# A change to a kernel

A Trainium2 kernel in Tile. Each change is traced through the code before it is run; then its result is given, and at the end why.

## The inputs

From the reference program:

~~~python
kernel_name = 'mk_adj_preln_d1_adj_768_a9e594'
def setup_inputs(seed: int = 0):
    np.random.seed(seed)
    _w = jnp.asarray
    def _rec_inputs():
        import jax
        import jax.numpy as jnp
        _gk = jax.random.key(seed)
        x = -0.0004039 + 1 * jax.random.normal(jax.random.fold_in(_gk, 1), (128, 64, 768), jnp.float32)
        _a = jax.random.bernoulli(jax.random.fold_in(_gk, 2), 0.0625, (128, 64, 64))
        _a = jnp.logical_or(_a, jnp.swapaxes(_a, -1, -2))
        _a = jnp.logical_or(_a, jnp.eye(64, dtype=bool))
        _af = _a.astype(jnp.float32)
        adj = _af
        return x, adj
    x, adj = _rec_inputs()
    def _L0_gnn_setup():
        import jax, jax.numpy as jnp
        import numpy as np
        B, S, H, L = (32, 512, 768, 2)
        def _layer_norm(z, a, b, eps=0.001):
            mu = jnp.mean(z, axis=-1, keepdims=True)
            sigma = jnp.std(z, axis=-1, keepdims=True, ddof=1)
            return (z - mu) / (sigma + eps) * a + b
        key = jax.random.key(seed)
        ks = jax.random.split(key, 6)
        hidden_state = jax.random.normal(ks[0], (B, S, H), dtype=jnp.float32)
        adjacency_matrix = (jax.random.uniform(ks[1], (B, S, S)) < 0.2).astype(jnp.float32)
        W_left = 0.05 * jax.random.normal(ks[2], (L, H, H), dtype=jnp.float32)
        W_right = 0.05 * jax.random.normal(ks[3], (L, H, H), dtype=jnp.float32)
        W_lin = 0.05 * jax.random.normal(ks[4], (L, H, H), dtype=jnp.float32)
        b_lin = jnp.zeros((L, H), dtype=jnp.float32)
        ln_a = jnp.ones((L, H), dtype=jnp.float32)
        ln_b = jnp.zeros((L, H), dtype=jnp.float32)
        return {'hidden_state': hidden_state, 'adjacency_matrix': adjacency_matrix, 'W_left': W_left, 'W_right': W_right, 'W_lin': W_lin, 'b_lin': b_lin, 'ln_a': ln_a, 'ln_b': ln_b}
    _L0_gnn_all = _L0_gnn_setup()
    _L0_gnn_in = {k: v for k, v in _L0_gnn_all.items() if k in ('W_left', 'W_right', 'W_lin', 'b_lin', 'ln_a', 'ln_b', )}
    del _L0_gnn_all
    return {
        "x": x,
        "adj": adj,
        "L0_gnn_W_left": _L0_gnn_in["W_left"],
        "L0_gnn_W_right": _L0_gnn_in["W_right"],
        "L0_gnn_W_lin": _L0_gnn_in["W_lin"],
        "L0_gnn_b_lin": _L0_gnn_in["b_lin"],
        "L0_gnn_ln_a": _L0_gnn_in["ln_a"],
        "L0_gnn_ln_b": _L0_gnn_in["ln_b"],
    }
~~~

## The kernel

This version passes the check below. Parts that the changes do not touch are left out, as marked.

~~~python
import math
from collections import deque
from contextlib import ExitStack
import concourse.bass as bass
import concourse.tile as tile
from concourse import mybir
from concourse._compat import with_exitstack
from concourse.masks import make_identity
F32 = mybir.dt.float32
I32 = mybir.dt.int32
AF = mybir.ActivationFunctionType
ALU = mybir.AluOpType
@with_exitstack
def kernel_body(
    ctx: ExitStack,
    tc: tile.TileContext,
    x: bass.AP,
    adj2: bass.AP,
    w_left: bass.AP,
    w_right: bass.AP,
    w_lin: bass.AP,
    b_lin: bass.AP,
# ... lines 23 to 25 left out
):
    nc = tc.nc
    B, S, H = x.shape
    L = w_lin.shape[0]
    P = 128
    C = H // P
    HH = H // 2
    K2 = 2
    D = K2 * P
    PAIR = P // S
    Q = 4
    T = Q * P
    TH = T // 2
    NB = B * S // T
    assert L == 2 and PAIR == 2 and C == 3 * K2 and TH == D
    EPS_IN, EPS_LN, EPS_ATT = 1e-5, 1e-3, 1e-10
    ISTEMPER = 1.0 / math.sqrt(H)
    const = ctx.enter_context(tc.tile_pool(name="const", bufs=1))
    wpool = ctx.enter_context(tc.tile_pool(name="weights", bufs=1))
    big = ctx.enter_context(tc.tile_pool(name="big", bufs=2))
    stat = ctx.enter_context(tc.tile_pool(name="stat", bufs=4))
    dram = ctx.enter_context(tc.tile_pool(name="dram", bufs=1, space=bass.MemoryType.DRAM))
    ps_st = ctx.enter_context(tc.tile_pool(name="ps_st", bufs=1, space=bass.MemoryType.PSUM))
    ctx.enter_context(tc.manual_schedule())
    NBB = T // S
    RINGS = 8
# ... lines 52 to 54 left out
    none = [None]
    def put(slot, *fs):
        plan.setdefault(slot, []).extend(fs)
    def put_all(slot, fs, step=1):
        for f in fs:
            if f is not None:
                put(slot, f)
            slot += step
        return slot
    def run(slot):
        if slot in plan:
            for f in plan.pop(slot):
                f()
        elif idle:
            f = idle.popleft()
            if f is not None:
                f()
    SRC = {"l": w_left, "r": w_right, "n": w_lin}
    RAW = {8: (0, 1), 12: (1, 1), 9: (2, 1), 13: (2, 0), 3: (0, 2), 10: (1, 2), 11: (0, 0), 6: (1, 0), 14: (2, 2)}
    W_SUMS = ((5, "+", 8, 12), (9, "+", 9, 8), (8, "+", 8, 13), (0, "+", 5, 13), (4, "+", 3, 10),
# ... lines 75 to 77 left out
    T_SUMS = (("ta", "+", "B0", "B2"), ("u1", "-", "B3", "B2"), ("u2", "-", "u1", "B0"), ("u0", "-", "B5", "B4"),
              ("u3", "-", "B1", "u0"), ("td", "+", "B3", "B4"), ("tb", "-", "B5", "B1"), ("te", "-", "B0", "u3"),
              ("tc", "+", "B1", "u2"), ("tg", "+", "B2", "B4"), ("tf", "+", "B3", "B5"))
    ORDER = ((5, "X", "ta", "+2"), (8, "Z", "u1", "-0+2"), (0, "X", "u2", "+3"), (1, "Y", "u3", "-3"),
# ... lines 82 to 84 left out
    FIRST = {0: ("X", 5), 1: ("Z", 8), 3: ("Y", 1), 5: ("V", 6), 9: ("V", 7), 12: ("V", 13)}
    W = {}
    W_OPS = ((1, 9, "-", 5, 4), (2, 10, "-", 8, 9), (2, 11, "-", 10, 7), (4, 12, "+", 6, 7), (5, 13, "-", 2, 9),
# ... lines 88 to 91 left out
    X_OPS = ((3, 12, "-", 7, 4), (3, 13, "-", 3, 12), (5, 14, "+", 4, 5), (5, 15, "+", 7, 14), (6, 17, "+", 4, 11),
# ... lines 93 to 98 left out
    PRODUCTS = ((1, 4, 1, True, "+0"), (9, 11, 2, True, "+3+7"), (11, 4, 0, True, "-8"), (7, 13, 0, False, "-b"),
# ... lines 100 to 106 left out
    NP = len(PRODUCTS)
    NU = NB // 2
    LAST_X, LAST_W = {}, {}
# ... lines 110 to 117 left out
    RING = [wpool.tile([P, 2, K2, D], F32, name=f"wp{i}") for i in range(RINGS)]
    ROOM = wpool.tile([P, 15 * K2 * D], F32, name="room")
    singles = [RING[(NU * NP + 1 + i) % RINGS][:, n] for i in range(RINGS) for n in range(2)]
    WS = [[dram.tile([P, 2, K2, D], F32, name=f"ws{l}_{i}") for i in range(NP)] for l in range(L)]
    def room(n, m):
        return ROOM[:, n * K2 * D:(n + m) * K2 * D]
    def paced(to, f):
        nc.vector.memset(to, 0.0)
        f()
    def raw_of(l, kind, i, j):
        v = SRC[kind][l].rearrange("(c p) o -> p c o", p=P)
        return v[:, j * K2:(j + 1) * K2, i * D:(i + 1) * D]
    def load_n(l):
        t = W[l, "n"] = [room(s, 1).rearrange("p (c d) -> p c d", c=K2) for s in range(len(ORDER))]
        return [lambda s=s, ij=ij: paced(t[s][:, 0, :1], lambda: nc.sync.dma_start(t[s], raw_of(l, "n", *ij)))
                for s, ij in RAW.items()]
    class Singles:
        def __init__(self, groups):
            self.free = [(n, k, limit, t) for n, (limit, ts) in enumerate(groups) for k, t in enumerate(ts)]
            self.held, self.age = {}, len(groups)
        def take(self, key, last):
            fit = [e for e in self.free if last <= e[2]]
            assert fit, ("no room", key, last)
            e = min(fit, key=lambda e: e[:2])
            self.free.remove(e)
            self.held[key] = e
            return e[3]
        def give(self, key):
            self.age += 1
            _, _, limit, t = self.held.pop(key)
            self.free.append((self.age, 0, limit, t))
        def __getitem__(self, key):
            return self.held[key][3]
    def weight_op(ss, kind, op, eng):
        i, o, sign, a, b = op
        t = ss.take((kind, o), LAST_W[o])
        if sign != "neg":
            added(eng, t, sign, ss[kind, a], ss[kind, b])
        else:
            eng.tensor_scalar_mul(t, ss[kind, a], -1.0)
    def dead(ss, kind, i):
        for n, last in LAST_W.items():
            if last == i:
                ss.give((kind, n))
    def keep_weight(l, ss, kind, i):
        nc.sync.dma_start(WS[l][i][:, "lr".index(kind)], ss[kind, PRODUCTS[i][0]])
    def stream(l, n):
        nc.sync.dma_start(RING[n % RINGS], WS[l][n % NP])
    def centre(l):
        t = W[l, "n"]
        for j in range(3):
            blocks = [s for s, (_, jj) in RAW.items() if jj == j]
            m = stat.tile([P, 3, K2], F32, name="wm", bufs=2)
            mean = stat.tile([P, K2], F32, name="wmm", bufs=2)
            def mean_of(m=m, mean=mean):
                nc.vector.reduce_sum(mean, m.rearrange("p n c -> p c n"), axis=mybir.AxisListType.X)
                nc.vector.tensor_scalar_mul(mean, mean, 1.0 / H)
            idle.extend(none * (4 if j == 0 else 0))
            for n, s in enumerate(blocks):
                idle.append(lambda n=n, s=s, m=m: nc.vector.reduce_sum(m[:, n], t[s], axis=mybir.AxisListType.X))
            idle.append(mean_of)
            for s in blocks:
                idle.append(lambda s=s, mean=mean: nc.vector.tensor_sub(
                    t[s], t[s], mean.unsqueeze(2).to_broadcast([P, K2, D])))
    def added(eng, o, sign, a, b):
        (eng.tensor_add if sign == "+" else eng.tensor_sub)(o, a, b)
    def sums_n(l):
        t = W[l, "n"]
        return [lambda o=o, s=s, a=a, b=b: added(nc.gpsimd, t[o], s, t[a], t[b]) for o, s, a, b in W_SUMS]
    def later(fs, apart):
        for f in fs:
            idle.extend(none * apart)
            idle.append(f)
    HT, TS = {}, {}
    cols = []
    def tokens_of(key):
        ht = HT[key]
        r = {f"B{2 * j + t}": ht[:, j * K2:(j + 1) * K2, t * TH:(t + 1) * TH] for j in range(3) for t in range(2)}
        r.update(TS.get(key, {}))
        return r
    free_ts = deque(range(12))
    held_ts = {}
    def new_ts(key):
        c = held_ts[key] = free_ts.popleft()
        return big.tile([P, K2, TH], F32, name=f"ts{c}", bufs=1)
    def free(key):
        free_ts.append(held_ts.pop(key))
    def sums_t(key, eng=nc.gpsimd):
        ts = TS[key] = {}
        def one(o, s, m, n):
            t = new_ts((key, o))
            b = tokens_of(key)
            added(eng, t, s, b[m], b[n])
            ts[o] = t
        return [lambda x=x: one(*x) for x in T_SUMS]
    def put_sums_t(key, first, step, base):
        fs = sums_t(key)
        put_all(first, fs[:5], step)
        for f, s in zip(fs[5:], (21, 22, 23, 24, 25, 27)):
            put(max(base + s, first + 5 * step), f)
    def tokens(l, U, n):
        if n >= 12:
            return TS[l, U][n]
        j, k = divmod(n, 4)
        return HT[1, l, 2 * U + k // 2][:, j * K2:(j + 1) * K2, k % 2 * TH:(k % 2 + 1) * TH]
    def token_op(l, U, op, eng):
        i, o, sign, a, b = op
        t = new_ts((l, U, o))
        added(eng, t, sign, tokens(l, U, a), tokens(l, U, b))
        TS.setdefault((l, U), {})[o] = t
    AHEAD_X = 4
    SLOTS = 4 * NP
    def put_token_ops(l, U, part):
        count = {}
        for op in X_OPS:
            n = count[op[0]] = count.get(op[0], 0) + 1
            slot = 4 * (op[0] - AHEAD_X) + n - 1
            if (slot < 0) == (part == "before"):
                put(slot + (SLOTS if slot < 0 else 0), lambda op=op: token_op(l, U, op, nc.gpsimd))
    def read(p, to, what, seen, copied=nc.scalar):
        todo = sorted(((int(what[n + 1], 16) in seen, n) for n in range(0, len(what), 2)))
        for old, n in todo:
            sign, o = what[n], int(what[n + 1], 16)
            if not old:
                seen.add(o)
                if copied is nc.vector:
                    nc.vector.tensor_scalar_mul(to(o), p, 1.0 if sign == "+" else -1.0)
                    continue
                nc.scalar.activation(to(o), p, AF.Copy, scale=1.0 if sign == "+" else -1.0)
            else:
                added(nc.vector, to(o), sign, to(o), p)
    def column(name, src):
        t = const.tile([P, C], F32, name=name)
        nc.sync.dma_start(t, src.rearrange("(c p) -> p c", p=P))
        return t
    KEPT = [[dram.tile([P, C, T], F32, name=f"h{l}_{u}") for u in range(NB)] for l in range(L)]
    ROWS = [dram.tile([NBB, S, H], F32, name=f"z_{u}") for u in range(NB)]
    ATT = [[dram.tile([P, Q, S], F32, name=f"att{l}_{u}") for u in range(NB)] for l in range(L)]
    eps_in = const.tile([P, 1], F32, name="eps_in")
    nc.gpsimd.memset(eps_in, EPS_IN)
    floor = const.tile([P, 1], F32, name="floor")
    nc.gpsimd.memset(floor, 1e-30)
    tri = const.tile([P, 2, S], F32, name="tri")
    KEEP = {}
    def constants(pool):
        KEEP["ident"] = pool.tile([P, P], F32, name="ident", bufs=1)
        make_identity(nc, KEEP["ident"])
        diff = pool.tile([P, S], I32, name="diff", bufs=1)
        for h in range(PAIR):
            r = slice(h * S, (h + 1) * S)
            nc.gpsimd.iota(diff[r], pattern=[[-1, S]], base=0, channel_multiplier=1)
        nc.vector.tensor_scalar(tri[:, 0, :], diff, 0.0, None, op0=ALU.is_le)
        nc.vector.tensor_scalar(tri[:, 1, :], diff, 0.0, None, op0=ALU.is_gt)
    def mean_var(mv, halves):
        st = stat.tile([P, 2, 6], F32, name="st", bufs=2)
        for n in range(2):
            nc.vector.bn_stats(st[:, n, :], halves[n])
        nc.vector.bn_aggr(mv, st)
    XR = {}
    turns = deque(range(4))
    def new_ht():
        turns.rotate(-1)
        return big.tile([P, C, T], F32, name=f"ht{turns[-1]}", bufs=1)
    def rows_tile(pool, g):
        if pool is not None:
            return pool.tile([P, 2, H], F32, name="x", bufs=2)
        return room(3 * g, 3).rearrange("p (a h) -> p a h", a=2)
    def blocks_tile(pool):
        if pool is not None:
            return pool.tile([P, H // 32, Q, 32], F32, name="xb", bufs=1)
        return room(6, 6).rearrange("p (b q j) -> p b q j", q=Q, j=32)
    def load_rows(l, u, pool=None):
        XR[l, u] = []
        for g in range(2):
            t = rows_tile(pool, g)
            for a in range(4):
                i = 4 * g + a
                src = x[u * NBB + i] if l == 0 else ROWS[u][i]
                nc.sync.dma_start(t[a * 32:(a + 1) * 32], src.rearrange("(k j) h -> j k h", k=2))
            XR[l, u].extend([t[:, 0, :], t[:, 1, :]])
    def load_h(which, l, u):
        ht = HT[which, l, u] = new_ht()
        nc.sync.dma_start(ht, KEPT[l][u])
    def affine(which, l, u, step=1):
        def part(c0):
            for c in range(c0, c0 + step):
                ht = HT[which, l, u][:, c, :]
                nc.scalar.activation(ht, ht, AF.Relu, bias=cols[1][:, c:c + 1], scale=cols[0][:, c:c + 1])
        return [lambda c=c: part(c) for c in range(0, C if l else 0, step)]
    def transpose_rows(l, u, pool=None):
        xr, todo = XR[l, u], []
        if l == 0:
            mv = stat.tile([P, Q, 2], F32, name="mv0", bufs=2)
            sd = stat.tile([P, Q], F32, name="sd0", bufs=2)
            rs = stat.tile([P, Q], F32, name="rs0", bufs=2)
            nb = stat.tile([P, Q], F32, name="nb0", bufs=2)
            def scale():
                nc.scalar.activation(sd, mv[:, :, 1], AF.Sqrt, bias=eps_in)
                nc.vector.reciprocal(rs, sd)
                nc.vector.scalar_tensor_tensor(nb, mv[:, :, 0], -1.0, rs, op0=ALU.mult, op1=ALU.mult)
            def norm(q):
                nc.scalar.activation(xr[q], xr[q], AF.Relu, bias=nb[:, q:q + 1], scale=rs[:, q:q + 1])
            norms = [lambda q=q: norm(q) for q in range(Q)]
            stats = [lambda q=q: mean_var(mv[:, q, :], [xr[q][:, :HH], xr[q][:, HH:]]) for q in range(Q)]
            for f in stats + none * (4 * (u < 4)) + [scale] + norms:
                todo.extend([f] + none * (u >= 4))
            todo.extend(none * (2 * (u < 4)))
        xb = blocks_tile(pool)
        def store():
            to = KEPT[l][u].rearrange("(b i) c t -> i c b t", b=4)
            for a in range(4):
                nc.sync.dma_start(to[:, :, :, a * P:(a + 1) * P],
                                  xb[a * 32:(a + 1) * 32].rearrange("i (c b) q j -> i c b (q j)", b=4))
        for q in range(Q):
            todo.append(lambda q=q: nc.vector.transpose(
                xb[:, :, q, :], xr[q].rearrange("p (b j) -> p b j", j=32)))
            todo.extend(none * (l or u >= 4))
        todo.append(store)
        return todo
    def places(pool, shapes, names):
        for n in names:
            shape, bufs = shapes[n]
            pool.tile(shape, F32, name=n, bufs=bufs)
    def pass_one(l, aside):
        with (tc.tile_pool(name=f"ps_one{l}", bufs=1, space=bass.MemoryType.PSUM) as ps,
              tc.tile_pool(name=f"one{l}", bufs=2, reuse_waits="tile") as sp):
            ADJ, CHAIN, M, SCORES = {}, {}, {}, {}
            shapes = {"m": ([P, C, NBB, 2, S], 2), "adj": ([P, Q, 2, S], 2), "wm": ([P, Q, 2, S], 2)}
            places(sp, shapes, ("m", "adj", "wm"))
            right = [ps.tile([P, 2 * TH], F32, name=f"right{n}") for n in range(2)]
            both = [ps.tile([P, 2 * TH], F32, name=f"both{n}") for n in range(2)]
            def spare(n):
                return RING[NU * NP % RINGS][:, n].rearrange("p c (q k s) -> p (c q) k s", k=2, s=S)
            def load_adj(u):
                ADJ[u] = spare(0) if u == NB - 1 else sp.tile([P, Q, 2, S], F32, name="adj")
                for h in range(PAIR):
                    nc.sync.dma_start(ADJ[u][h * S:(h + 1) * S].rearrange("p s k i -> p s (k i)"), adj_t[u, h])
                CHAIN[u] = chain(u)
            def softmax(u):
                return [lambda: next(CHAIN[u], None)] * 15
            def masked(u):
                return lambda: next(CHAIN[u])
            def scores(u, bank):
                ht, m = HT[1, l, u], M[u]
                p = SCORES[u] = bank.rearrange("p (q m) -> p q m", q=Q)
                for q in range(Q):
                    for c in range(C):
                        for h in range(PAIR):
                            b = q * PAIR + h
                            mb = m[:, c, b].rearrange("p k j -> p (k j)")
                            for e in (0, 32):
                                nc.tensor.matmul(p[h * S + e:h * S + e + 32, q, e:e + 95],
                                                 ht[:, c, b * S + e:b * S + e + 32], mb[:, e:e + 95],
                                                 start=(c == 0), stop=(c == C - 1))
            def chain(u):
                adj = ADJ[u]
                wm = spare(1) if u == NB - 1 else sp.tile([P, Q, 2, S], F32, name="wm", bufs=2)
# ... lines 375 to 387 left out
                yield
                nc.scalar.activation(v, v, AF.Exp, scale=ISTEMPER)
                yield
                nc.vector.tensor_mul(v, v, adj[:, :, 1, :])
                s = stat.tile([P, Q], F32, name="s", bufs=2)
# ... lines 393 to 397 left out
                yield
                at = flat[:, :Q * S].rearrange("p (g q i) -> p g q i", g=2, q=Q)
                nc.vector.transpose(at.rearrange("p g q i -> p q g i"),
                                    v.rearrange("p q (g j) -> p q g j", g=2))
                to = ATT[l][u].rearrange("(b g j) q (h i) -> b h g j q i", b=2, g=2, h=2)
                for a in range(4):
                    for g in range(2):
                        yield
                        nc.sync.dma_start(to[a // 2, a % 2, g], at[a * 32:(a + 1) * 32, g])
            TURNS = {0: 0, 2: 1}
            HELD = {NP - 1: 1, 0: 2, 1: 3}
            sent = [RINGS - 1 if l else NP + 5]
            def project(U, weights, done):
                bank, seen, late = {}, (set(), set()), []
                for i, (w, t, at, new, what) in enumerate(PRODUCTS):
                    for k in range(2):
                        ns = S - 1 if k and U < NU - 1 else S
                        if new:
                            bank[k, at] = (right[at - 1] if k and at else
                                           ps_st.tile([P, 2 * TH], F32, name="V" if k else "XYZ"[at]))
                        p = bank[k, at][:, :NBB * ns].rearrange("p (g b s) -> p g b s", g=2, s=ns)
                        wk, tk = weights(i, k), tokens(l, U, t)
                        for g in range(2):
                            for c in range(K2):
                                nc.tensor.matmul(p[:, g], wk[:, c, g * P:(g + 1) * P],
                                                 tk[:, c, :].rearrange("p (b s) -> p b s", s=S)[:, :, :ns],
                                                 start=(new and g == c == 0), stop=(c == K2 - 1),
                                                 skip_group_check=True)
                            if g == 0:
                                run(4 * i + 2 * k)
                        late.append((k, p, ns, what))
                        if k and i in TURNS:
                            if U:
                                scores(2 * U - 2 + TURNS[i], both[TURNS[i]])
                            M[2 * U + TURNS[i]] = sp.tile([P, C, NBB, 2, S], F32, name="m", bufs=2)
                        now, late = late[::-1], []
                        for kk, pp, n, todo in now:
                            if any(2 * U + int(o, 16) % 4 // 2 not in M for o in todo[1::2]):
                                late.append((kk, pp, n, todo))
                                continue
                            read(pp, lambda o: M[2 * U + o % 4 // 2][:, o // 4 * K2:(o // 4 + 1) * K2,
                                                                     o % 2 * 4:o % 2 * 4 + 4, kk, :n], todo, seen[kk])
                        run(4 * i + 2 * k + 1)
                    for n, last in LAST_X.items():
                        if last == i and n >= 12:
                            free((l, U, n))
                    done(i)
            def streamed(U):
                def done(i):
                    while sent[0] < min(U * NP + i + RINGS - HELD.get(i, 0), NU * NP):
                        if U and i == 2 and sent[0] == U * NP + RINGS - 2:
                            nc.scalar.copy(RING[sent[0] % RINGS][:, 0, 0, :1], eps_in)
                            stream(l, sent[0])
                        else:
                            stream(l, sent[0])
                        sent[0] += 1
                return (lambda i, k: RING[(U * NP + i) % RINGS][:, k]), done
            def first():
                constants(sp)
                rows = x.rearrange("(n k h) s f -> n k (h s) f", k=Q, h=PAIR)
                ROWS8 = ((0, 0), (0, 2), (1, 1), (1, 3), (0, 1), (0, 3), (1, 0), (1, 2))
# ... lines 459 to 461 left out
                spared = big.tile([P, 4, D], F32, name="bias", bufs=1)
                rest = [spared[:, 2 * n:2 * n + 2].rearrange("p c d -> p (c d)") for n in range(2)]
                rest.append(big.tile([P, K2, TH], F32, name="ts12", bufs=1).rearrange("p c t -> p (c t)"))
                put(SLOTS - 1, lambda: free_ts.append(12))
                ss = Singles(((20, chunks(2)), (23, chunks(3)), (25, early),
                              (NP, [s.rearrange("p (c d) -> p c d", c=K2) for s in rest]
# ... lines 468 to 470 left out
                def load_x(n):
                    nc.sync.dma_start(xs[n], rows[ROWS8[n]])
                def load_raw(n):
                    for kind in "lr":
                        nc.sync.dma_start(ss.take((kind, n), LAST_W[n]), raw_of(0, kind, *divmod(n, 3)))
                def load_more():
                    load_raw(order[0])
                    for n in (2, 3):
                        load_x(n)
                    for n in order[1:5]:
                        load_raw(n)
                    for n in (4, 5):
                        load_x(n)
                    for n in order[5:]:
                        load_raw(n)
                    for n in (6, 7):
                        load_x(n)
                for n in (0, 1):
                    load_x(n)
                warm = stat.tile([P, 1], F32, name="warm", bufs=1)
                nc.scalar.activation(warm, eps_in, AF.Sqrt)
                p = ps_st.tile([P, 2 * TH], F32, name="V")
# ... lines 493 to 495 left out
                mv = stat.tile([P, 8, 2], F32, name="mv8", bufs=1)
                sd, rs, nb = (stat.tile([P, 8], F32, name=n, bufs=1) for n in ("sd8", "rs8", "nb8"))
                hts = [new_ht() for _ in range(2)]
                for n in range(2):
                    HT[1, 0, n] = hts[n]
                def stats(n):
                    mean_var(mv[:, n, :], [xs[n][:, :HH], xs[n][:, HH:]])
                    nc.scalar.activation(sd[:, n:n + 1], mv[:, n, 1:], AF.Sqrt, bias=eps_in)
                def inverse(n):
                    nc.vector.reciprocal(rs[:, n:n + 1], sd[:, n:n + 1])
                    nc.vector.tensor_scalar(nb[:, n:n + 1], mv[:, n, :1], rs[:, n:n + 1], -1.0,
                                            op0=ALU.mult, op1=ALU.mult)
                def norm(n):
                    nc.scalar.activation(xs[n], xs[n], AF.Relu, bias=nb[:, n:n + 1], scale=rs[:, n:n + 1])
                PAIRS = {}
                def turn(n):
                    if n == 1:
                        banks = [ps_st.tile([P, 2 * TH], F32, name="Z"), right[1]]
                    elif n == 3:
                        banks = [ps_st.tile([P, 2 * TH], F32, name="X"), ps_st.tile([P, 2 * TH], F32, name="V")]
                    else:
                        banks = both
                    for m, p in enumerate(banks):
                        for c in range(3):
                            nc.tensor.transpose(p[:, c * P:(c + 1) * P],
                                                xs[n][:, (3 * m + c) * P:(3 * m + c + 1) * P], KEEP["ident"])
                    PAIRS[n] = banks
                def settle(n):
                    blk, q = ROWS8[n]
                    for m, p in enumerate(PAIRS.pop(n)):
                        to = hts[blk][:, 3 * m:3 * m + 3].rearrange("p c (a g s) -> p g c a s", a=4, g=2)
                        to = to[:, q // 2, :, q % 2 * 2:q % 2 * 2 + 2, :]
                        (nc.vector.tensor_copy if m and n < 4 else nc.scalar.copy)(
                            to, p[:, :3 * P].rearrange("p (c a s) -> p c a s", c=3, a=2))
                def weight_ops(i, kind):
                    eng = nc.gpsimd if kind == "r" and i > 1 and i not in (12, 13) else nc.vector
                    return [lambda op=op: weight_op(ss, kind, op, eng) for op in W_OPS if op[0] == i]
                stats(0)
                stats(1)
                inverse(0)
                norm(0)
                inverse(1)
                turn(0)
                norm(1)
                stats(2)
                settle(0)
                turn(1)
                settle(1)
                inverse(2)
                norm(2)
                stats(3)
                inverse(3)
                norm(3)
                for kind in "lr":
                    for f in weight_ops(1, kind):
                        f()
                put(0, lambda: turn(2), lambda: settle(2))
                put(1, lambda: turn(3), lambda: settle(3))
                for i in range(2, NP):
                    fs = weight_ops(i, "l") + weight_ops(i, "r")
                    put_all(max(2, 4 * (i - 1) - 3), fs)
                for n, (s0, s1, s2, s3) in {4: (3, 4, 5, 8), 5: (6, 7, 8, 12), 6: (13, 14, 15, 19),
                                            7: (17, 18, 20, 24)}.items():
                    put(s0, lambda n=n: stats(n))
                    put(s1, lambda n=n: inverse(n))
                    put(s2, lambda n=n: norm(n))
                    put(s3, lambda n=n: turn(n), lambda n=n: settle(n))
                put(3, lambda: load_rows(0, 2))
                count = {}
                for op in X_OPS:
                    n = count[op[0]] = count.get(op[0], 0) + 1
                    put(max(4, 4 * (op[0] - 2)) + n - 1, lambda op=op: token_op(0, 0, op, nc.gpsimd))
                def done(i):
                    for kind in "lr":
                        keep_weight(0, ss, kind, i)
                        dead(ss, kind, i)
                    if i == 25:
                        for n in range(5):
                            stream(0, NP + n)
                return (lambda i, k: ss["lr"[k], PRODUCTS[i][0]]), done
            def chunks(n):
                t = big.tile([P, C, T], F32, name=f"ht{n}", bufs=1)
                return [t[:, c].rearrange("p (c d) -> p c d", c=K2) for c in range(C)]
            weights, done = first() if l == 0 else streamed(0)
            if l == 0:
                put(30, lambda: load_adj(0), lambda: load_adj(1))
                put(29, lambda: cols.extend([column("a_col", ln_a[0]), column("b_col", ln_b[0])]))
            else:
                turns[1], turns[2] = turns[2], turns[1]
                load_rows(l, 2)
                load_adj(0)
                load_adj(1)
                warm = stat.tile([P, 1], F32, name="warm", bufs=1)
                put(8, lambda: nc.scalar.activation(warm, eps_in, AF.Exp))
            for U in range(NU):
                if U:
                    weights, done = streamed(U)
                if l or U:
                    put_token_ops(l, U, "after")
                if l == 0 and U == 1:
                    for n in range(2):
                        put(20 + 6 * n, lambda n=n: nc.sync.dma_start(KEPT[0][n], HT[1, 0, n]))
                if U + 1 < NU:
                    def block(n, slot):
                        u = 2 * U + 2 + n
                        *todo, store = transpose_rows(l, u)
                        slot = put_all(slot, todo)
                        put(slot + 6, store)
                        if u + 1 < NB:
                            put(SLOTS - 4 if U == 0 and l == 0 and n else slot + 7, lambda: load_rows(l, u + 1))
                        slot = max(slot + 15, (92, 103)[n]) if U == 0 and l == 0 else slot + 15
                        put(slot, lambda: load_h(1, l, u))
                        if l:
                            put_all(slot + 20, affine(1, l, u))
                    if l:
                        starts = (6 if U else 20, 48)
                    else:
                        starts = (8, 52) if U else (26, 62)
                    for n, slot in enumerate(starts):
                        put(slot - 1, lambda n=n, slot=slot: block(n, slot))
                    if U:
                        for n in range(2):
                            steps = softmax(2 * U - 2 + n)
                            slot = put_all(20 + 40 * n if l else (34, 76)[n], steps[:6], 2)
                            slot = put_all(slot, steps[6:] + [lambda n=n: load_adj(2 * U + n)])
                            put(slot + 11, masked(2 * U + n))
                    else:
                        for n in range(2):
                            put((40 if l else 106) + 2 * n, masked(n))
                    put_token_ops(l, U + 1, "before")
                else:
                    for n in range(2):
                        put(12 + 28 * n, lambda n=n: load_h(2, l, n))
                        put_all(38 + 28 * n, affine(2, l, n))
                    for n in range(2):
                        steps = softmax(2 * U - 2 + n)
                        put_all(put_all(14 + 28 * n, steps[:6], 2), steps[6:])
                    put(40, lambda: load_adj(2 * U))
                    put(54, masked(2 * U))
                    put(SLOTS - 24, lambda: load_adj(2 * U + 1))
                    put(SLOTS - 10, masked(2 * U + 1))
                    put_sums_t((2, l, 0), 94, 2, 85)
                if U in aside:
# ... lines 639 to 644 left out
            idle.clear()
            AHEAD.append(fresh(l, 0, (0, 1)))
            scores(NB - 2, both[0])
            scores(NB - 1, ps_st.tile([P, 2 * TH], F32, name="Z"))
# ... lines 649 to 652 left out
    rows = {}
    def row(name, src, n0, n1, to):
        rows[name] = to
        nc.sync.dma_start(to, bass.AP(tensor=src.tensor, offset=src.offset + n0, ap=[[0, P], [1, n1 - n0]]))
    def bias(l):
        t = big.tile([P, 4, D], F32, name="bias", bufs=1)
        later([lambda i=i, to=to: paced(t[:, to, :1], lambda: row(f"b{i}", b_lin[l], i * D, (i + 1) * D, t[:, to]))
               for i, to in enumerate((1, 2, 0))], 3)
        bm = stat.tile([P, 3], F32, name="bm", bufs=1)
        bs = stat.tile([P, 1], F32, name="bs", bufs=1)
        def mean():
            nc.vector.reduce_sum(bm, t[:, :3], axis=mybir.AxisListType.X)
            nc.vector.reduce_sum(bs, bm, axis=mybir.AxisListType.X)
        def centred():
            nc.vector.tensor_scalar_mul(bs, bs, -1.0 / H)
            nc.vector.tensor_scalar_add(t[:, :3], t[:, :3], bs)
        def combined():
            nc.vector.tensor_add(t[:, 1], t[:, 1], t[:, 0])
            nc.vector.tensor_add(t[:, 3], t[:, 1], t[:, 2])
        def negated(n):
            nc.vector.tensor_scalar_mul(t[:, n], t[:, n], -1.0)
        later([mean, centred, combined, lambda: negated(0), lambda: negated(2)], 3)
        return t
    AHEAD = []
    PRELOAD = {0: 0, 3: 1, 5: 2, 9: 3}
    def fresh(l, i, rs):
        bank = ps_st.tile([P, 2 * TH], F32, name=FIRST[i][0])
        b = bank.rearrange("p (r d) -> p r d", r=2)[:, :len(rs)]
        if i in PRELOAD:
            nc.scalar.copy(b, rows["bias", l][:, PRELOAD[i]].unsqueeze(1).to_broadcast([P, len(rs), D]))
        return b
    def pass_two(l, aside):
        last = l == L - 1
        with (tc.tile_pool(name=f"ps_two{l}", bufs=1, space=bass.MemoryType.PSUM) as ps,
              tc.tile_pool(name=f"two{l}", bufs=2, reuse_waits="tile") as sp):
            def aux(n):
                return ps.tile([P, 2, T], F32, name=f"aux{n}")
            if last:
                for name, src in (("a", ln_a), ("b", ln_b)):
                    row(name, src[l], 0, H, sp.tile([P, H], F32, name=name, bufs=1))
            else:
                places(sp, {"hl": ([P, Q, H], 2), "at": ([P, Q, S], 2), "x": ([P, 2, H], 2),
                            "xb": ([P, H // 32, Q, 32], 1), "z": ([P, H], 4)}, ("hl", "at", "x", "xb", "z"))
            AT, HL = {}, {}
            def load_at(u):
                AT[u] = sp.tile([P, Q, S], F32, name="at", bufs=2)
                nc.sync.dma_start(AT[u], ATT[l][u])
            def context(u, r):
                hl, at = HL[u], AT[u]
                lo, hi = slice(0, S), slice(S, P)
                cx = [aux(n) for n in range(2)]
                for n in range(2):
                    for (j, k, i) in ((lo, 0, lo), (hi, 0, hi), (lo, 1, hi), (hi, 1, lo)):
                        q = r + 2 * k
                        m = n if j == lo else 1 - n
                        nc.tensor.matmul(cx[k][i, m, :HH], at[j, q, :], hl[j, q, m * HH:(m + 1) * HH],
                                         start=True, stop=True)
                return [c[:, :, :HH] for c in cx]
            def context_block(u):
                hl, at = HL[u], AT[u]
                lo, hi = slice(0, S), slice(S, P)
                banks = [aux(n) for n in range(2)]
                x, y = (ps_st.tile([P, 2 * TH], F32, name=n) for n in "XY")
                wide = {(1, 0): y, (1, 1): x, (0, 0): banks[0][:, 0], (0, 1): banks[0][:, 1]}
                parts = {}
                for r in (1, 0):
                    for k in range(2):
                        parts[r, k] = [wide[r, k], banks[1][:, k, r * D:(r + 1) * D]]
                    for n, cut in enumerate((slice(0, T), slice(T, H))):
                        for j, k, i in ((lo, 0, lo), (hi, 0, hi), (lo, 1, hi), (hi, 1, lo)):
                            q = r + 2 * k
                            nc.tensor.matmul(parts[r, k][n][i], at[j, q, :], hl[j, q, cut], start=True, stop=True)
                return parts
            def batch(r, k, h):
                return 4 * (h if k == 0 else 1 - h) + r + 2 * k
            XS = {}
            def last_block(u):
                rest = new_ht().rearrange("p c t -> p (c t)")
                rows["-b"] = sp.tile([P, H], F32, name="nb", bufs=1)
                for r in range(2):
                    XS[u, r] = [rest[:, n * H:(n + 1) * H] for n in (2 * r, 2 * r + 1)]
                def load(r):
                    for k in range(2):
                        for h in range(PAIR):
                            nc.sync.dma_start(XS[u, r][k][h * S:(h + 1) * S], x[u * NBB + batch(r, k, h)])
                put(1, lambda: load(1))
                put(6, lambda: nc.gpsimd.tensor_scalar_mul(rows["-b"], rows["b"], -1.0))
                put(20, lambda: load(0))
                def offset():
                    t = stat.tile([P, 1], F32, name="hold", bufs=1)
                    nc.gpsimd.tensor_copy(t, XS[u - 1, 1][1][:, :1])
                    for xs in XS[u, 1]:
                        nc.gpsimd.tensor_add(xs, xs, rows["b"])
                put(42, offset)
            def finish_last(u, r):
                cx = context(u, r)
                zs = [sp.tile([P, H], F32, name="z", bufs=4) for _ in range(2)]
                squares = sp.tile([P, Q, H], F32, name="hl", bufs=2)
                two = "p (n d) -> p n d"
                xs = XS[u, r]
                of = stat.tile([P, 2, 2], F32, name="of", bufs=1)
                ss, rs = ([of[:, n, k:k + 1] for k in range(2)] for n in range(2))
                for k in (1, 0):
                    nc.scalar.activation(squares[:, k].rearrange(two, n=2), cx[k], AF.Square, accum_out=ss[k])
                    nc.vector.tensor_tensor(zs[1 - k].rearrange(two, n=2), cx[1 - k],
                                            rows["a"].rearrange(two, n=2), op=ALU.mult)
                    nc.scalar.activation(rs[k], ss[k], AF.Sqrt, bias=floor, scale=1.0 / (H - 1.0))
                for k in (1, 0):
                    nc.vector.tensor_scalar_add(rs[k], rs[k], EPS_LN)
                    nc.vector.reciprocal(rs[k], rs[k])
                    nc.vector.scalar_tensor_tensor(zs[k], zs[k], rs[k], rows["-b"], op0=ALU.mult, op1=ALU.max)
                    nc.vector.tensor_add(xs[k], xs[k], zs[k])
                    for h, queue in enumerate((nc.sync, nc.scalar)):
                        queue.dma_start(out[u * NBB + batch(r, k, h)], xs[k][h * S:(h + 1) * S])
                return []
            def residual(u, r):
                XS[u, r] = [sp.tile([P, H], F32, name="xr", bufs=4) for _ in range(2)]
                for k in range(2):
                    for h in range(PAIR):
                        nc.sync.dma_start(XS[u, r][k][h * S:(h + 1) * S], x[u * NBB + batch(r, k, h)])
            def finish_block(u, more):
                parts = context_block(u)
                tiles = ((0, 0), (0, 1), (1, 0), (1, 1))
                zs = {t: sp.tile([P, H], F32, name="z", bufs=4) for t in tiles}
                cut = (slice(0, T), slice(T, H))
                for t in ((1, 1), (1, 0)):
                    nc.vector.tensor_copy(zs[t][:, cut[0]], parts[t][0])
                    parts[t][0] = zs[t][:, cut[0]]
                    if t == (1, 1):
                        AHEAD.append(fresh(l, 0, more))
                ss = stat.tile([P, Q, 2], F32, name="ssb", bufs=2)
                sd = stat.tile([P, Q], F32, name="sdb", bufs=2)
                rs = stat.tile([P, Q], F32, name="rsb", bufs=2)
                def squares(t):
                    junk = zs[0, t[1]]
                    for n in range(2):
                        nc.scalar.activation(junk[:, cut[n]], parts[t][n], AF.Square,
                                             accum_out=ss[:, 2 * t[0] + t[1], n:n + 1])
                def deviation():
                    nc.vector.reduce_sum(sd, ss, axis=mybir.AxisListType.X)
                    nc.scalar.activation(sd, sd, AF.Sqrt, bias=floor, scale=1.0 / (H - 1.0))
                def inverse():
                    nc.vector.tensor_scalar_add(rs, sd, EPS_LN)
                    nc.vector.reciprocal(rs, rs)
                def scaled(t):
                    by = rs[:, 2 * t[0] + t[1]:2 * t[0] + t[1] + 1]
                    for n in range(2):
                        nc.scalar.activation(zs[t][:, cut[n]], parts[t][n], AF.Copy, scale=by)
                    kept(u, *t, zs[t])
                order = ((1, 1), (1, 0), (0, 0), (0, 1))
                for f, slots in ((squares, (25, 26, 28, 29)), (scaled, (33, 34, 35, 36))):
                    for n, t in zip(slots, order):
                        put(n, lambda f=f, t=t: f(t))
                put(30, deviation)
                put(32, inverse)
            def kept(u, r, k, z):
                for h in range(PAIR):
                    nc.sync.dma_start(ROWS[u][batch(r, k, h)], z[h * S:(h + 1) * S])
            def finish(u, r):
                cx = context(u, r)
                zs = [sp.tile([P, H], F32, name="z", bufs=4) for _ in range(2)]
                if last and not u and not r:
                    residual(u, r)
                two = "p (n d) -> p n d"
                ss = stat.tile([P, 2], F32, name="ss", bufs=2)
                sd = stat.tile([P, 2], F32, name="sd1", bufs=2)
                rs = stat.tile([P, 2], F32, name="rs1", bufs=2)
                for k in range(2):
                    nc.scalar.activation(zs[k].rearrange(two, n=2), cx[k], AF.Square, accum_out=ss[:, k:k + 1])
                nc.scalar.activation(sd, ss, AF.Sqrt, bias=floor, scale=1.0 / (H - 1.0))
                def inverse():
                    nc.vector.tensor_scalar_add(rs, sd, EPS_LN)
                    nc.vector.reciprocal(rs, rs)
                def scaled(k):
                    if last:
                        nc.vector.scalar_tensor_tensor(
                            zs[k].rearrange(two, n=2), cx[k], rs[:, k:k + 1],
                            rows["a"].rearrange(two, n=2), op0=ALU.mult, op1=ALU.mult)
                        nc.gpsimd.tensor_add(zs[k], zs[k], rows["b"])
                        return
                    if (u, r, k) == (NB - 1, 1, 1):
                        nc.vector.tensor_scalar_mul(zs[k].rearrange(two, n=2), cx[k], rs[:, k:k + 1])
                    else:
                        nc.scalar.activation(zs[k].rearrange(two, n=2), cx[k], AF.Copy, scale=rs[:, k:k + 1])
                    kept(u, r, k, zs[k])
                def done(k):
                    if last:
                        xs = XS[u, r]
                        nc.vector.scalar_tensor_tensor(xs[k], zs[k], 0.0, xs[k], op0=ALU.max, op1=ALU.add)
                        for h in range(PAIR):
                            nc.sync.dma_start(out[u * NBB + batch(r, k, h)], xs[k][h * S:(h + 1) * S])
                        if k and u + r < NB - 1 and (u, r) != (NB - 2, 0):
                            residual(u + r, 1 - r)
                steps = [lambda f=f, k=k: f(k) for f in (scaled, done) for k in range(2)]
                return [inverse] + (steps if last else steps[:2])
            def linear(u, rs, base, ends, more):
                b, w = tokens_of((2, l, u)), W[l, "n"]
                if rs[0] == 0:
                    HL[u] = sp.tile([P, Q, H], F32, name="hl", bufs=2)
                hl, seen = HL[u], set()
                bank = {"X": AHEAD.pop()}
                early = {0: 3, 2: 5, 6: 9}
                for i, (s, at, t, _) in enumerate(ORDER):
                    if i in FIRST and i not in PRELOAD:
                        bank[at] = fresh(l, i, rs)
                    p = bank[at]
                    for n, r in enumerate(rs):
                        for c in range(K2):
                            nc.tensor.matmul(p[:, n], b[t][:, c, r * P:(r + 1) * P], w[s][:, c, :],
                                             start=(i in FIRST and i not in PRELOAD and n == c == 0),
                                             stop=(c == K2 - 1), skip_group_check=True)
                        if n == 0:
                            run(base + 2 * i)
                    read(p, lambda o: hl[:, o % 2 * 2 + rs[0]:o % 2 * 2 + rs[0] + len(rs), o // 2 * D:(o // 2 + 1) * D],
                         ORDER[i][3], seen, nc.vector if (len(rs), rs[0], i) == (1, 0, 2) and not last else nc.scalar)
                    if rs[-1]:
                        if ((2, l, u), t) in held_ts:
                            free(((2, l, u), t))
                    if i in early:
                        bank[FIRST[early[i]][0]] = fresh(l, early[i], rs)
                    if i == 11 and more and 12 not in ends:
                        AHEAD.append(fresh(l, 0, more))
                    if i in ends:
                        what, slots = ends[i]
                        if slots:
                            for f, n in zip(finish(*what), slots):
                                put(n, f)
                        else:
                            finish_block(what, more)
                    run(base + 2 * i + 1)
# ... lines 883 to 910 left out
                        put_token_ops(1, 0, "before")
# ... lines 912 to 927 left out
    def bias_aside(l):
        def begin():
            rows["bias", l] = bias(l)
        return begin
    def one_aside(l):
        def begin():
            idle.extend(none * 8)
            later(load_n(l), 0)
            centre(l)
            later(sums_n(l), 0)
        return begin
    def two_aside():
        ss = Singles(((NP, singles),))
        def raw(kind, n):
            t = ss.take((kind, n), LAST_W[n])
            paced(t[:, 0, :1], lambda: nc.sync.dma_start(t, raw_of(1, kind, *divmod(n, 3))))
        def kept(kind, i):
            keep_weight(1, ss, kind, i)
            dead(ss, kind, i)
        def begin():
            for kind in "lr":
                idle.extend([lambda n=n, kind=kind: raw(kind, n) for n in range(9)])
                idle.extend(none * (12 if kind == "l" else 4))
                for i in range(NP):
                    for op in W_OPS:
                        if op[0] == i:
                            idle.extend([lambda op=op, kind=kind: weight_op(ss, kind, op, nc.gpsimd), None])
                    if idle[-1] is None:
                        idle.pop()
                    idle.append(lambda i=i, kind=kind: kept(kind, i))
        return begin
# ... lines 959 to 963 left out
def kernel(x, adj, L0_gnn_W_left, L0_gnn_W_right, L0_gnn_W_lin, L0_gnn_b_lin, L0_gnn_ln_a, L0_gnn_ln_b):
# ... lines 965 to 980 left out
    for name, a in given.items():
        arrays[f"in_{name}_dram"] = a = np.ascontiguousarray(a)
        args.append(nc.dram_tensor(f"in_{name}_dram", a.shape, mybir.dt.from_np(a.dtype), kind="ExternalInput").ap())
    args.append(nc.dram_tensor("out_0_dram", x.shape, F32, kind="ExternalOutput").ap())
# ... lines 985 to 989 left out
~~~

## The check

Each version is built for the chip and then run in the instruction-level simulator with its race detector on. The run must end, and the outputs must be finite and agree with the reference within bounds. A version can fail by a data race, a semaphore race, a deadlock, NaN or inf, wrong values, a read of memory that it has not written, or a refusal by the build. The simulator fills memory that was never written with NaN and refuses most reads of bytes that still belong to an earlier tile. Tile gives a tile its slot at its first write; tiles of one tag take their slots in the order in which the code first writes them, while other ready work may be reordered; a deadlock over slots is found when the kernel is built. The race detector takes semaphore waits and drains, with what follows from them, as order. Queue order serves between TensorE's matmuls and transposes, except in the row-tile case below; on another engine it does not order a compute instruction's write after an earlier compute instruction's read, whatever the distance. It also counts as data races, when nothing orders them, two engines on one PSUM bank and 32-partition quadrant, reads included; two matmuls from different row tiles of one tiling mode into one bank and quadrant; and two Pool instructions in which different Q7 cores both read or both write the same 16 partitions, the cores being counted from each operand's start partition. A wait on an engine's compute instruction covers its earlier compute instructions. Most reads of SBUF or PSUM bytes last written under another tensor's name are refused, padding included.

## Change 1, to the kernel above

~~~diff
--- before.py
+++ after.py
@@ -691,7 +691,7 @@
                 for name, src in (("a", ln_a), ("b", ln_b)):
                     row(name, src[l], 0, H, sp.tile([P, H], F32, name=name, bufs=1))
             else:
-                places(sp, {"hl": ([P, Q, H], 2), "at": ([P, Q, S], 2), "x": ([P, 2, H], 2),
+                places(sp, {"hl": ([P, Q, H], 4), "at": ([P, Q, S], 2), "x": ([P, 2, H], 2),
                             "xb": ([P, H // 32, Q, 32], 1), "z": ([P, H], 4)}, ("hl", "at", "x", "xb", "z"))
             AT, HL = {}, {}
             def load_at(u):
~~~

### Trace

1. The diff has one hunk. In `pass_two`, on the not-`last` branch, the `places` entry for tag "hl" goes from `([P, Q, H], 2)` to `([P, Q, H], 4)`. It touches SBUF pool `two0`, tag "hl", and the buffer count passed to `pool.tile(shape, F32, name=n, bufs=bufs)`. No instruction, PSUM bank, semaphore, shape or index changes. The `last` branch, pass 1, does not call `places`.

2. Size of one "hl" slot: Q=4, H=768, so 4*768*4 = 12288 bytes per partition. Two slots take 24576 bytes and four take 49152. The growth is 24576 bytes, which is not small, so the total has to be added.

3. Pools open for the whole kernel, in bytes per partition. `RING` is 8 tiles of 2*2*256*4 = 4096, giving 32768. `ROOM` is 15*2*256*4 = 30720. In `big`, the four `ht` tiles are [P, 6, 512], 12288 each, giving 49152. The `ts` tiles are [P, 2, 256], 2048 each; `free_ts = deque(range(12))` plus `ts12` makes 13, giving 26624. `bias` is [P, 4, 256], 4096. These sum to 143360. `tri` adds 512, and `eps_in`, `floor`, `a_col`, `b_col` take 32 each after padding, 128 in all. The subtotal is 144000, without the `stat` pool.

4. Pool `two0` before the change: "hl" 24576; "at" 2*1024 = 2048; "x" is [P, 2, 768], 6144 each, 12288; "xb" is [P, 24, 4, 32], 12288; "z" is 4*3072 = 12288. The sum is 63488. With step 3 this makes 207488, plus `stat`. The Trainium skill's SBUF page gives 224 KiB active less 16 KiB of DMA descriptor scratch, so 208 KiB, or 212992 bytes. About 5504 bytes remain for `stat`. Its tiles are 32 to 64 bytes each with up to two slots in the printed lines (`st`, `wm`, `mv8`, `ssb` and the like), around 1 to 2 KiB. The passing kernel therefore fits, which agrees with the count.

5. After the change: 207488 + 24576 = 232064 bytes, before `stat`. That is 19072 bytes above 212992. It is also above the 229376 bytes of physical SRAM, so even an allocator that gave away the descriptor scratch has no place for it.

6. Could `two0` share bytes with another pool? `pass_one` opens `one{l}` in its own `with`, and leaves it at the end of the pass, so its "m" tiles are not in the sum above. The pools `const`, `weights`, `big` and `stat` are entered through `ctx.enter_context` and live throughout. Nothing in step 3 is released while `two0` is open; `new_ht` and `new_ts` use fixed names with `bufs=1`. The total stands as a simultaneous one.

7. Do the two extra slots really cost space, given that `linear` asks `sp.tile([P, Q, H], F32, name="hl", bufs=2)`? Tiles of a tag share its slots, and `places` names the tag first, with 4. If the tag keeps the first or the greater count, the pool needs the 24576 extra bytes. If the builder demands equal counts for one tag, it refuses the kernel on the mismatch. Only if the later 2 replaces the 4, or if a never-written placeholder claims nothing, would the layout stay as before. The Trainium skill does not say which. The purpose of `places`, fixing the order and counts of the tags at the start of the pool, speaks for the 4 being taken.

8. Synchronisation: more "hl" slots would only lengthen the distance before a slot is reused. `HL[u]` is written by `read` in `linear` and read in `context` and `context_block` under the same tile. `finish_last` also takes tag "hl" for `squares`, but in pool `two1`, whose count is untouched. No new read, write or wait arises.

9. The body of `context_block` and `finish_block` as printed takes only "z" tiles from this pool, with bufs=4 as in `places`, so no second mismatch is added. Left-out lines could only add to the total.

10. Weighing: the one finding is space. The tag grows by 24576 bytes where some 4 to 5 KiB are free, and the sum surpasses the whole partition. It would be met at build, ahead of any simulation. The remaining doubt is the treatment of unlike `bufs` for one tag; if the 2 wins, the kernel is unchanged and passes. The forecast is a refusal by the build for lack of SBUF space.

Verdict before the run: the build refuses it (chance of passing: 7 in 100).

### Result

The version was refused by the build.

~~~text
AssertionError: In a pool, same tags must have the same bufs, align_bytes and offset, but bufs 2 != 4 or align_bytes 32 != 32 or offset None != None for hl
  line 986, in kernel: kernel_body(tc, *args)
  line 960, in kernel_body: pass_two(0, {0: two_aside()})
  line 906, in pass_two: linear(u, (0, 1), 0, ends, (0, 1) if u + 2 < NB else (0,))
  line 851, in linear: HL[u] = sp.tile([P, Q, H], F32, name="hl", bufs=2)
~~~

## Trying a fix

Step 7 named this refusal only as one possibility. The message's 4 is the count `places` gives tag "hl" in `two0`; its 2 is the `bufs=2` of `HL[u] = sp.tile(...)` in `linear`, reached from `pass_two(0, ...)`. Alignment and offset agree. The changed `places` line set it off. A repair that keeps the four slots must ask 4 there while `two1`, shared with `finish_last`, stays at 2, and must find 24576 bytes by steps 3 to 5. Tag "x" holds 2*6144 and "xb" 12288 bytes, together exactly two "hl" slots. Letting a row pair and the transposed blocks take "hl" slots keeps four slots within `two0`'s former 63488 bytes.

~~~diff
--- before.py
+++ after.py
@@ -279,16 +279,18 @@
         turns.rotate(-1)
         return big.tile([P, C, T], F32, name=f"ht{turns[-1]}", bufs=1)
-    def rows_tile(pool, g):
-        if pool is not None:
-            return pool.tile([P, 2, H], F32, name="x", bufs=2)
+    def rows_tile(pair, g):
+        if pair is not None:
+            return pair[:, 2 * g:2 * g + 2, :]
         return room(3 * g, 3).rearrange("p (a h) -> p a h", a=2)
     def blocks_tile(pool):
         if pool is not None:
-            return pool.tile([P, H // 32, Q, 32], F32, name="xb", bufs=1)
+            t = pool.tile([P, Q, H], F32, name="hl", bufs=4)
+            return t.rearrange("p q h -> p (q h)").rearrange("p (b q j) -> p b q j", q=Q, j=32)
         return room(6, 6).rearrange("p (b q j) -> p b q j", q=Q, j=32)
     def load_rows(l, u, pool=None):
         XR[l, u] = []
+        pair = None if pool is None else pool.tile([P, Q, H], F32, name="hl", bufs=4)
         for g in range(2):
-            t = rows_tile(pool, g)
+            t = rows_tile(pair, g)
             for a in range(4):
                 i = 4 * g + a
@@ -692,6 +694,5 @@
                     row(name, src[l], 0, H, sp.tile([P, H], F32, name=name, bufs=1))
             else:
-                places(sp, {"hl": ([P, Q, H], 4), "at": ([P, Q, S], 2), "x": ([P, 2, H], 2),
-                            "xb": ([P, H // 32, Q, 32], 1), "z": ([P, H], 4)}, ("hl", "at", "x", "xb", "z"))
+                places(sp, {"hl": ([P, Q, H], 4), "at": ([P, Q, S], 2), "z": ([P, H], 4)}, ("hl", "at", "z"))
             AT, HL = {}, {}
             def load_at(u):
@@ -849,5 +850,5 @@
                 b, w = tokens_of((2, l, u)), W[l, "n"]
                 if rs[0] == 0:
-                    HL[u] = sp.tile([P, Q, H], F32, name="hl", bufs=2)
+                    HL[u] = sp.tile([P, Q, H], F32, name="hl", bufs=2 if last else 4)
                 hl, seen = HL[u], set()
                 bank = {"X": AHEAD.pop()}
~~~

Every printed request for "hl" in `two0` now asks 4, and `two1` keeps 2. The space is 49152 + 2048 + 12288 = 63488 bytes, as before the change. Two live "hl" tiles, one row pair and one block tile need four slots at most, so slots should suffice. The risk lies in the left-out lines: they likely call `load_rows` and `transpose_rows` with `sp`, and mixed lifetimes in one tag could deadlock or expose another tag mismatch. Chance of passing: 77 in 100.

The patched version passed the check.

The run confirms that the equal counts build and that no deadlock over slots arises; the patch was not run on a chip. That rows and blocks also take the four slots rests on left-out callers: no printed call passes a pool to `load_rows` or `transpose_rows`. The patch cures the fault but gives up slots reserved for "x" and "xb", so "hl" shares its four. "must find 24576 bytes" overstates: step 5's shortfall is 19072 plus `stat`. The forecast guessed at the left-out callers, and the run raised no objection.

## Why change 1 failed

The builder's own assertion gives the rule: within one pool, tiles of one tag must have the same bufs, align_bytes and offset. It compares the declarations when `tile()` is called, before any question of space. Before the change the entry in `places` and the call in `linear` agreed. The request in `finish_last` belongs to `two1`, where `places` is not called.

On a chip. The build refuses this version, so no program exists and nothing reaches a chip.

The trace in hindsight. The verdict was right, but its chosen cause was wrong: step 10 names "a refusal by the build for lack of SBUF space". Step 7 held the real cause as one of several guesses; the message settles that doubt and excludes both the case where the 4 is taken, towards which step 7 leans, and the case where the 2 wins. Step 10's "some 4 to 5 KiB" does not follow from step 4: 5504 less 1024 to 2048 leaves 3456 to 4480 bytes. The sums 207488, 232064 and the excess of 19072 recount correctly, but whether space would have been refused was not run: the patched version keeps `two0` at 63488 bytes.

To carry over. When a change alters the `bufs`, `align_bytes` or `offset` of a tag in one place, find every `tile()` call for that tag in the same pool and compare these values before adding up space: the builder requires them to be equal.
